# A change to a kernel

A Trainium2 kernel in raw Bass. Each change is traced through the code before it is run; then its result is given, and at the end why.

## The inputs

From the reference program:

~~~python
kernel_name = 'mk_adj_resnorm_d1_adj_r2_7bb461'
_drawn_inputs = setup_inputs
def setup_inputs(seed: int=0):
    np.random.seed(seed)
    _w = jnp.asarray
    def _rec_inputs():
        import jax
        import jax.numpy as jnp
        _gk = jax.random.key(seed)
        x = 7.22e-05 + 1 * jax.random.normal(jax.random.fold_in(_gk, 1), (16, 512, 512), jnp.float32)
        _w = (1.0 + jnp.arange(512, dtype=jnp.float32)) ** (-0.5)
        _w = _w / _w.mean()
        _pij = jnp.clip(0.0078125 * _w[:, None] * _w[None, :], 0.0, 1.0)
        _a = jax.random.uniform(jax.random.fold_in(_gk, 2), (512, 512)) < _pij
        _a = jnp.logical_or(_a, jnp.eye(512, dtype=bool))
        _af = _a.astype(jnp.float32)
        adj = _af
        return (x, adj)
    x, adj = _rec_inputs()
    def _L0_gnn_setup():
        import jax, jax.numpy as jnp
        import numpy as np
        EPS = 1e-08
        def _row_stochastic_causal(A, causal_mask):
            A = A * causal_mask
            deg = jnp.maximum(A.sum(axis=-1, keepdims=True), EPS)
            return A / deg
        key = jax.random.key(seed)
        k = jax.random.split(key, 5)
        B, N, D = (4, 1024, 512)
        s = 1.0 / np.sqrt(D)
        h = jax.random.normal(k[0], (B, N, D), dtype=jnp.float32)
        W_lang = jax.random.normal(k[1], (D, D), dtype=jnp.float32) * s
        W_grav = jax.random.normal(k[2], (D, D), dtype=jnp.float32) * s
        W_V = jax.random.normal(k[3], (D, D), dtype=jnp.float32) * s
        W_O = jax.random.normal(k[4], (D, D), dtype=jnp.float32) * s
        causal_mask = jnp.tril(jnp.ones((N, N), dtype=jnp.float32))
        gate_logit = jnp.zeros((), jnp.float32)
        log_sigma = jnp.zeros((), jnp.float32)
        return {'h': h, 'causal_mask': causal_mask, 'W_lang': W_lang, 'W_grav': W_grav, 'W_V': W_V, 'W_O': W_O, 'gate_logit': gate_logit, 'log_sigma': log_sigma}
    _L0_gnn_all = _L0_gnn_setup()
    _L0_gnn_in = {k: v for k, v in _L0_gnn_all.items() if k in ('W_lang', 'W_grav', 'W_V', 'W_O', 'gate_logit', 'log_sigma')}
    del _L0_gnn_all
    return {'x': x, 'adj': adj, 'L0_gnn_W_lang': _L0_gnn_in['W_lang'], 'L0_gnn_W_grav': _L0_gnn_in['W_grav'], 'L0_gnn_W_V': _L0_gnn_in['W_V'], 'L0_gnn_W_O': _L0_gnn_in['W_O'], 'L0_gnn_gate_logit': _L0_gnn_in['gate_logit'], 'L0_gnn_log_sigma': _L0_gnn_in['log_sigma']}
def setup_inputs(seed=0):
    import zlib
    import numpy as np
    out = dict(_drawn_inputs(seed))
    spreads = {}
    factors = {}
    for name, (base, spread) in spreads.items():
        noise = np.random.default_rng([zlib.crc32(name.encode()), seed]).standard_normal(out[name].shape)
        drawn = base * np.exp(spread * noise) if base else spread * noise
        out[name] = jnp.asarray(drawn.astype(out[name].dtype))
    for name, factor in factors.items():
        out[name] = (out[name] * factor).astype(out[name].dtype)
    return out
~~~

## The kernel

This version passes the check below. Parts that the changes do not touch are left out, as marked.

~~~python
from contextlib import ExitStack
import concourse.bass as bass
from concourse import mybir
ALU = mybir.AluOpType
ACT = mybir.ActivationFunctionType
F32 = mybir.dt.float32
F32R = mybir.dt.float32r
P = 128
EPS_DEG = 1e-8
EPS_NORM = 1e-8
EPS_LN = 1e-5
RING = 4
Q = 32
WARM_UP = 10
G_BLOCKS = [(0, 1, 2), (1, 2, 3), (2, 3), (0, 3)]
OFF_BLOCKS = [(i, j) for i in range(4) for j in G_BLOCKS[i] if j != i]
START = [(kind, k) for k in range(4) for kind in ("xT", "wgT")] + [("wlT", k) for k in range(4)]
PROLOGUE = ([("zg", k) for k in range(4)] + [("zl", k) for k in range(3)] + [("wvo", k) for k in range(4)]
            + [("zl", 3)] + [("u", k) for k in range(4)])
BATCH = ([("zg", 1, 0), ("hsq", 0, 0), ("zg", 1, 1), ("zg", 1, 2), ("zg", 1, 3), ("zl", 1, 0), ("r", 0, 0),
          ("zl", 1, 1), ("zl", 1, 2), ("zl", 1, 3), ("u", 1, 0), ("u", 1, 1), ("u", 1, 2),
          ("u", 1, 3), ("out", 0, 0), ("out", 0, 1), ("out", 0, 2),
          ("out", 0, 3)])
LAST = (BATCH[:10]
        + [("u", 1, 0), ("kT", 0, 0), ("kT", 0, 1), ("out", 0, 0), ("hsq", 1, 0), ("kT", 0, 2), ("kT", 0, 3),
           ("out", 0, 1), ("out", 0, 2), ("r", 1, 0), ("u", 1, 1), ("u", 1, 2), ("u", 1, 3), ("kT", 1, 0),
           ("out", 0, 3), ("kT", 1, 1), ("out", 1, 0), ("kT", 1, 2), ("out", 1, 1), ("kT", 1, 3), ("out", 1, 2),
           ("out", 1, 3)])
SPLIT = ("zg", "zl", "u", "kT")
assert len(BATCH) % 2 == 0
def splits(tiles):
    return [t for t in tiles if t[0] in SPLIT]
class Stream:
    def __init__(self, names, tiles, split, first):
        self.place = {t: n for n, t in enumerate(names)}
        self.place_split = {t: n for n, t in enumerate(splits(names))}
        self.tiles, self.split, self.first = tiles, split, first
    def number(self, name):
        return self.tiles + self.place[name]
    def upto(self, name):
        return self.tiles + (self.place[name] + 1)
    def split_upto(self, name):
        return self.split + (self.place_split[name] + 1)
    def bank(self, name):
        return (self.first + self.place[name]) % RING
def graph_attention(nc, x, adj, w_lang, w_grav, w_v, w_o, gate_logit, log_sigma, out):
    B, N, D = x.shape
    T = N // P
    QN = P // Q
# ... lines 50 to 54 left out
    x_blocks = x.rearrange("b (c j) (k a i) -> b a j k c i", j=Q, k=T, i=Q)
    w_o_blocks = w_o.rearrange("(c j) (k a i) -> a j k c i", j=Q, k=T, i=Q)
    def natural(w):
        return w.rearrange("(t p) d -> p t d", p=P)
    with ExitStack() as ctx:
        def sb(name, shape, dt=F32):
            return ctx.enter_context(nc.sbuf_tensor(name, shape, dt))
        def sem(name):
            return ctx.enter_context(nc.semaphore(name))
        def hi_lo(name):
            return sb(name + "_hi", [P, T, D], F32R), sb(name + "_lo", [P, T, D], F32R)
        wgT, wlT, wvo = hi_lo("wgT"), hi_lo("wlT"), hi_lo("wvo")
        xT, zg, zl, kT = hi_lo("xT"), hi_lo("zg"), hi_lo("zl"), hi_lo("kT")
        u = [hi_lo("u_even"), hi_lo("u_odd")]
        xb = sb("xb", [P, T, N])
        whole = sb("whole", [P, 2, N])
        y = sb("y", [P, T, D])
        ag = sb("ag", [P, T, N])
        al = sb("al", [P, T, N])
        mask = sb("mask", [P, T, N])
        mask_r = sb("mask_r", [P, T, N])
        off = sb("off", [P, len(OFF_BLOCKS), P])
# ... lines 77 to 79 left out
        hsq = sb("hsq", [P, T])
        nsq = sb("nsq", [P, T])
# ... lines 82 to 102 left out
        g_bank = [ctx.enter_context(nc.psum_tensor(f"g_bank{i}", [P, N], F32)) for i in range(T)]
        ring = [ctx.enter_context(nc.psum_tensor(f"ring{i}", [P, N], F32)) for i in range(RING)]
        xb_loaded, y_loaded, stored = sem("xb_loaded"), sem("y_loaded"), sem("stored")
# ... lines 106 to 115 left out
        whole_transposed, whole_hi, whole_split = sem("whole_transposed"), sem("whole_hi"), sem("whole_split")
        stream_ready, hi_written, evacuated = sem("stream_ready"), sem("hi_written"), sem("evacuated")
        gg_rows, gg_diag, gg_off, gg_full = sem("gg_rows"), sem("gg_diag"), sem("gg_off"), sem("gg_full")
        gl_rows, gl_diag, gl_off, gl_full = sem("gl_rows"), sem("gl_diag"), sem("gl_off"), sem("gl_full")
# ... lines 120 to 123 left out
        al_masked, k_ready = sem("al_masked"), sem("k_ready")
        deg_step = sem("deg_step")
        DEG_G, DEG_ALL = 3, 7
        kT_turned, kT_hi_written, kT_split = sem("kT_turned"), sem("kT_hi_written"), sem("kT_split")
        bn_written, moments, var_ready, rstd_ready, y_done = (
            sem("bn_written"), sem("moments"), sem("var_ready"), sem("rstd_ready"), sem("y_done"))
        block = ctx.enter_context(nc.Block())
        def all_batches(engine, batch, last_two):
            per, per_split = len(BATCH), len(splits(BATCH))
            with engine.Fori(0, (B - 2) // 2) as pair:
                for parity in range(2):
                    b = pair * 2 + parity
                    batch(b, parity, Stream(BATCH, b * per + n_pro, b * per_split + n_pro, parity * per % RING))
            b = B - 2
            last_two(b, Stream(LAST, b * per + n_pro, b * per_split + n_pro, 0))
        @block.sync
        def _(sp):
            def load_blocks(tile, blocks, loaded):
                for a in range(QN):
                    sp.dma_start(tile[a * Q:(a + 1) * Q, :, :].rearrange("j k (c i) -> j k c i", i=Q),
                                 blocks[a]).then_inc(loaded, 16)
            def store_rows(b, rows=y):
                for i in range(T):
                    sp.wait_ge(y_done, b * T + (i + 1))
                    sp.dma_start(out_rows[b][i], rows[:, i, :]).then_inc(stored, 16)
            def load_residual(b):
                sp.wait_ge(stored, b * (16 * T))
                sp.dma_start(y[:, :, :], x_rows[b]).then_inc(y_loaded, 16)
            for k in range(T):
                sp.dma_start(y[:, :, k * P:(k + 1) * P], x_rows[0][:, :, k * P:(k + 1) * P])\
                    .then_inc(x0_loaded[k], 16)
            sp.dma_start(wl_nat[:, :, :], natural(w_lang)).then_inc(wl_loaded, 16)
            sp.dma_start(wv_nat[:, :, :], natural(w_v)).then_inc(wv_loaded, 16)
            load_blocks(wo_blocks, w_o_blocks, wo_loaded)
            sp.dma_start(gate_in, gate_logit.to_broadcast([P, 1])).then_inc(scalars_loaded, 16)
            sp.dma_start(sig_in, log_sigma.to_broadcast([P, 1])).then_inc(scalars_loaded, 16)
            sp.dma_start(mask[:, :, :], natural(adj)).then_inc(adj_loaded, 16)
            sp.wait_ge(wv_split, T)
            load_blocks(xb, x_blocks[1], xb_loaded)
            def batch(b, parity, stream):
                sp.wait_ge(whole_transposed, b * T + 2 * T)
                load_blocks(xb, x_blocks[b + 2], xb_loaded)
                store_rows(b)
                load_residual(b + 1)
            def last_two(b, stream):
                sp.wait_ge(whole_transposed, b * T + 2 * T)
                sp.dma_start(y_last[:, :, :], x_rows[b + 1]).then_inc(y_last_loaded, 16)
                store_rows(b)
                store_rows(b + 1, y_last)
            all_batches(sp, batch, last_two)
            sp.wait_ge(stored, 16 * T * B)
        @block.tensor
        def _(pe):
            def claim_bank(n):
                if not isinstance(n, int) or n >= RING:
                    pe.wait_ge(evacuated, n - (RING - 1))
            def transposed(bank, blocks):
                for j, blk in enumerate(blocks):
                    last = nc.tensor.transpose(bank[:, j * P:(j + 1) * P], blk, ident[:, :])
                return last
# ... lines 184 to 188 left out
            def product(psum, left, right):
                for k in range(T):
                    last = product_step(psum, left, right, k)
                return last
            def column_block(pair, i):
                return lambda k: tuple(t[:, k, i * P:(i + 1) * P] for t in pair)
            def whole_row(pair):
                return lambda k: tuple(t[:, k, :] for t in pair)
            def project(bank, kind, i):
                if kind == "zg":
                    last = product(bank[:, :], column_block(wgT, i), whole_row(xT))
                elif kind == "zl":
                    last = product(bank[:, :], column_block(wlT, i), whole_row(xT))
                else:
                    last = product(bank[:, :], column_block(xT, i), whole_row(wvo))
                last.then_inc(stream_ready, 1)
# ... lines 205 to 211 left out
            def mirror(full):
                for s, (i, j) in enumerate(OFF_BLOCKS):
                    last = nc.tensor.transpose(g_bank[j][:, i * P:(i + 1) * P], off[:, s, :], ident[:, :])
                last.then_inc(full, 1)
# ... lines 216 to 262 left out
            class Steps:
                def __init__(self, b, stream):
                    self.b, self.stream = b, stream
                def begin(self, name):
                    claim_bank(self.stream.number(name))
                    return ring[self.stream.bank(name)]
                def gram_g(self, db, row_tiles=range(T)):
                    for i in row_tiles:
                        gram_row(zg, i, gg_rows)
                def gram_l(self, db):
                    for i in range(T):
                        pe.wait_ge(exp_arg, (self.b + db) * T + (i + 1))
                        gram_row(zl, i, gl_rows)
                def mirror_g(self, db):
                    pe.wait_ge(gg_off, (self.b + db) * T + T)
                    mirror(gg_full)
                    pe.wait_ge(hsq_widened, (self.b + db) + 1)
                    self.column_as_rows("hsq", db, hsq_wide)
                def mirror_l(self, db):
                    pe.wait_ge(gl_off, (self.b + db) * T + T)
                    mirror(gl_full)
                def r_as_rows(self, db):
                    pe.wait_ge(r_widened, (self.b + db) + 1)
                    self.column_as_rows("r", db, r_wide)
                def column_as_rows(self, kind, db, wide):
                    bank = self.begin((kind, db, 0))
                    nc.tensor.transpose(bank[:, 0:P], wide[:, :, :].rearrange("p s t -> p (s t)"), ident[:, :])\
                        .then_inc(stream_ready, 1)
                def project(self, kind, i):
                    bank = self.begin((kind, 1, i))
                    if (kind, i) == ("zg", 0):
                        pe.wait_ge(whole_split, self.b * T + 2 * T)
                    project(bank, kind, i)
                def transpose_k(self, db, i):
                    bank = self.begin(("kT", db, i))
                    pe.wait_ge(k_ready, (self.b + db) * T + (i + 1))
                    transposed(bank, [al[:, i, j * P:(j + 1) * P] for j in range(T)]).then_inc(stream_ready, 1)
                def transpose_whole_k(self):
                    for i in range(T):
                        pe.wait_ge(k_ready, self.b * T + (i + 1))
                        transposed(g_bank[i], [al[:, i, j * P:(j + 1) * P] for j in range(T)]).then_inc(kT_turned, 1)
                def aggregate(self, db, i, parity):
                    bank = self.begin(("out", db, i))
                    if ("kT", db, i) in self.stream.place:
                        pe.wait_ge(evacuated, self.stream.upto(("kT", db, i)))
                    else:
                        pe.wait_ge(kT_split, self.b * T + (i + 1))
                    kT_i = [t[:, i, :].rearrange("p (k n) -> p k n", n=P) for t in kT]
                    product(bank[:, :], lambda k: tuple(t[:, k, :] for t in kT_i), whole_row(u[parity]))\
                        .then_inc(stream_ready, 1)
            def batch(b, parity, stream):
                s = Steps(b, stream)
                s.gram_g(0)
                s.project("zg", 0)
                s.mirror_g(0)
                for i in range(1, T):
                    s.project("zg", i)
                s.gram_l(0)
                s.project("zl", 0)
                s.mirror_l(0)
                s.r_as_rows(0)
                for i in range(1, T):
                    s.project("zl", i)
                for i in range(3):
                    s.project("u", i)
                s.transpose_whole_k()
                s.project("u", 3)
                for i in range(T):
                    s.aggregate(0, i, parity)
            def last_two(b, stream):
                s = Steps(b, stream)
                s.gram_g(0)
                s.project("zg", 0)
                s.mirror_g(0)
                for i in range(1, T):
                    s.project("zg", i)
                s.gram_l(0)
                s.project("zl", 0)
                s.mirror_l(0)
                s.r_as_rows(0)
                for i in range(1, T):
                    s.project("zl", i)
                s.project("u", 0)
                pe.wait_ge(evacuated, stream.upto(("zg", 1, T - 1)))
                pe.wait_ge(al_masked, b * T + T)
                s.gram_g(1, range(T - 1))
                s.transpose_k(0, 0)
                s.gram_g(1, [T - 1])
                s.transpose_k(0, 1)
                s.aggregate(0, 0, 0)
                s.mirror_g(1)
                s.transpose_k(0, 2)
                s.transpose_k(0, 3)
                s.aggregate(0, 1, 0)
                s.gram_l(1)
                s.aggregate(0, 2, 0)
                s.r_as_rows(1)
                s.mirror_l(1)
                s.project("u", 1)
                s.project("u", 2)
                s.project("u", 3)
                s.transpose_k(1, 0)
                s.aggregate(0, 3, 0)
                s.transpose_k(1, 1)
                pe.wait_ge(evacuated, stream.upto(("u", 1, T - 1)))
                for i in range(T):
                    s.aggregate(1, i, 1)
                    if i + 2 < T:
                        s.transpose_k(1, i + 2)
            all_batches(pe, batch, last_two)
        @block.scalar
        def _(act):
# ... lines 375 to 379 left out
            def split_hi(bank, ready, pair, i):
                act.wait_ge(stream_ready, ready)
                nc.scalar.activation(pair[0][:, i, :], bank[:, :], ACT.Copy).then_inc(hi_written, 1)
            def whole_hi_part(b, k, pair):
                act.wait_ge(whole_transposed, b * T + (k + 1))
                nc.scalar.activation(pair[0][:, k, :], whole[:, k % 2, :], ACT.Copy).then_inc(whole_hi, 1)
# ... lines 386 to 404 left out
            class Steps:
                def __init__(self, b, stream):
                    self.b, self.stream = b, stream
                def hi(self, kind, db, i, pair):
                    name = (kind, db, i)
                    split_hi(ring[self.stream.bank(name)], self.stream.upto(name), pair, i)
                def hi_k(self, i):
                    act.wait_ge(kT_turned, self.b * T + (i + 1))
                    nc.scalar.activation(kT[0][:, i, :], g_bank[i][:, :], ACT.Copy).then_inc(kT_hi_written, 1)
                def copy_off(self, db, diag_read, done, row_tiles=range(T)):
                    for i in row_tiles:
                        mine = [s for s, (a, _) in enumerate(OFF_BLOCKS) if a == i]
                        j0 = OFF_BLOCKS[mine[0]][1]
                        act.wait_ge(diag_read, (self.b + db) * T + (i + 1))
                        nc.scalar.activation(off[:, mine[0]:mine[-1] + 1, :],
                                             g_bank[i][:, j0 * P:(j0 + len(mine)) * P]
                                             .rearrange("p (c n) -> p c n", n=P), ACT.Copy).then_inc(done, 1)
                def widen(self, db, ready, count, col, wide, done):
                    act.wait_ge(ready, count)
                    nc.scalar.activation(wide[:, :, :], col[:, :].unsqueeze(1).to_broadcast([P, P // T, T]),
                                         ACT.Copy).then_inc(done, 1)
                def widen_hsq(self, db):
                    self.widen(db, gg_diag, (self.b + db) * T + T, hsq, hsq_wide, hsq_widened)
                def widen_r(self, db):
                    self.widen(db, r_ready, (self.b + db) + 1, r, r_wide, r_widened)
                def exp(self, db, i):
                    act.wait_ge(exp_arg, (self.b + db) * T + (i + 1))
                    nc.scalar.activation(ag[:, i, :], ag[:, i, :], ACT.Exp, scale=inv_sigma2).then_inc(exp_done, 1)
                def scale_ag(self, db):
                    act.wait_ge(deg_step, (self.b + db) * DEG_ALL + DEG_G)
                    for i in range(T):
                        nc.scalar.activation(ag[:, i, :], ag[:, i, :], ACT.Copy, scale=scale_g[:, i:i + 1])\
                            .then_inc(ag_scaled, 1)
            def until_zl(s):
                s.copy_off(0, gg_diag, gg_off)
                s.widen_hsq(0)
                s.hi("zg", 1, 0, zg)
                s.exp(0, 0)
                s.hi("zg", 1, 1, zg)
                s.exp(0, 1)
                s.exp(0, 2)
                s.hi("zg", 1, 2, zg)
                s.exp(0, 3)
                s.hi("zg", 1, 3, zg)
                s.copy_off(0, gl_diag, gl_off)
                s.widen_r(0)
                s.hi("zl", 1, 0, zl)
                s.hi("zl", 1, 1, zl)
                s.scale_ag(0)
                s.hi("zl", 1, 2, zl)
                s.hi("zl", 1, 3, zl)
            def batch(b, parity, stream):
                s = Steps(b, stream)
                until_zl(s)
                for i in range(3):
                    s.hi("u", 1, i, u[1 - parity])
                for i in range(T):
                    s.hi_k(i)
                s.hi("u", 1, 3, u[1 - parity])
                for k in range(T):
                    whole_hi_part(b + 2, k, xT)
            def last_two(b, stream):
                s = Steps(b, stream)
                until_zl(s)
                s.hi("u", 1, 0, u[1])
                s.copy_off(1, gg_diag, gg_off, range(T - 1))
                s.hi("kT", 0, 0, kT)
                s.copy_off(1, gg_diag, gg_off, [T - 1])
                s.widen_hsq(1)
                s.hi("kT", 0, 1, kT)
                s.hi("kT", 0, 2, kT)
                s.hi("kT", 0, 3, kT)
                for i in range(T):
                    s.exp(1, i)
                s.copy_off(1, gl_diag, gl_off)
                s.widen_r(1)
                s.scale_ag(1)
                s.hi("u", 1, 1, u[1])
                s.hi("u", 1, 2, u[1])
                s.hi("u", 1, 3, u[1])
                s.hi("kT", 1, 0, kT)
                for i in range(1, T):
                    s.hi("kT", 1, i, kT)
            all_batches(act, batch, last_two)
        @block.vector
        def _(dve):
            def split_lo(bank, hi_count, pair, i):
                dve.wait_ge(hi_written, hi_count)
                nc.vector.tensor_tensor(pair[1][:, i, :], bank[:, :], pair[0][:, i, :].bitcast(F32),
                                        ALU.subtract).then_inc(evacuated, 1)
# ... lines 495 to 500 left out
            def whole_lo_part(b, k, pair):
                dve.wait_ge(whole_hi, b * T + (k + 1))
                nc.vector.tensor_tensor(pair[1][:, k, :], whole[:, k % 2, :], pair[0][:, k, :].bitcast(F32),
                                        ALU.subtract).then_inc(whole_split, 1)
            def x_transpose(b, k):
                if k == 0:
                    dve.wait_ge(xb_loaded, b * (16 * QN))
                whole_transpose(b, k, xb)
# ... lines 509 to 543 left out
            class Steps:
                def __init__(self, b, stream):
                    self.b, self.stream = b, stream
                def rows(self, db, i):
                    return (self.b + db) * T + (i + 1)
                def lo(self, kind, db, i, pair):
                    name = (kind, db, i)
                    split_lo(ring[self.stream.bank(name)], self.stream.split_upto(name), pair, i)
                def lo_k(self, i):
                    dve.wait_ge(kT_hi_written, self.rows(0, i))
                    nc.vector.tensor_tensor(kT[1][:, i, :], g_bank[i][:, :], kT[0][:, i, :].bitcast(F32),
                                            ALU.subtract).then_inc(kT_split, 1)
                def diagonals(self, db, rows_done, factor, col, done, row_tiles=range(T)):
                    for i in row_tiles:
                        dve.wait_ge(rows_done, self.rows(db, i))
                        nc.vector.scalar_tensor_tensor(
                            out=diag_out[:, i, :], in0=g_bank[i][:, i * P:(i + 1) * P], scalar=factor,
                            in1=ident[:, :], op0=ALU.mult, op1=ALU.mult, accum_out=col[:, i:i + 1])\
                            .then_inc(done, 1)
                def repeat_row(self, kind, db):
                    bank = ring[self.stream.bank((kind, db, 0))]
                    dve.wait_ge(stream_ready, self.stream.upto((kind, db, 0)))
                    nc.vector.memset(wait_carrier[:, ("hsq", "r").index(kind)], 0.0)
                    for t in range(T):
                        last = nc.vector.stream_shuffle(row[:, t * P:(t + 1) * P], bank[:, 0:P], [t] * Q)
                    last.then_inc(evacuated, 1)
                def exponent(self, db, i):
                    nc.vector.scalar_tensor_tensor(
                        out=ag[:, i, :], in0=g_bank[i][:, :], scalar=hsq[:, i:i + 1], in1=row[:, :],
                        op0=ALU.subtract, op1=ALU.subtract).then_inc(exp_arg, 1)
                def exponents_row(self, db):
                    self.repeat_row("hsq", db)
                    dve.wait_ge(gg_full, (self.b + db) + 1)
                    dve.wait_ge(evacuated, self.stream.upto(("hsq", db, 0)))
                def mask_ag(self, db, i):
                    dve.wait_ge(exp_done, self.rows(db, i))
                    nc.vector.scalar_tensor_tensor(
                        out=ag[:, i, :], in0=ag[:, i, :], scalar=1.0, in1=mask[:, i, :],
                        op0=ALU.min, op1=ALU.mult, accum_out=sum_g[:, i:i + 1]).then_inc(ag_masked, 1)
                def scale_of_ag(self, db):
                    dve.wait_ge(ag_masked, self.rows(db, T - 1))
                    step = (self.b + db) * DEG_ALL
                    nc.vector.tensor_scalar_max(deg[:, 0, :], sum_g[:, :], EPS_DEG).then_inc(deg_step, 1)
                    dve.wait_ge(deg_step, step + 1)
                    nc.vector.reciprocal(deg[:, 1, :], deg[:, 0, :]).then_inc(deg_step, 1)
                    dve.wait_ge(deg_step, step + 2)
                    nc.vector.tensor_scalar_mul(scale_g[:, :], deg[:, 1, :], w_g).then_inc(deg_step, 1)
                def clamp_norms(self, db):
                    dve.wait_ge(gl_diag, self.rows(db, T - 1))
                    nc.vector.tensor_scalar_max(nsq_max[:, :], nsq[:, :], EPS_NORM * EPS_NORM)\
                        .then_inc(r_clamped, 1)
                def scale_first_mask(self, db):
                    dve.wait_ge(evacuated, self.stream.upto(("r", db, 0)))
                    nc.vector.tensor_tensor(mask_r[:, 0, :], mask[:, 0, :], row[:, :], ALU.mult)\
                        .then_inc(first_mask_r_ready, 1)
                def mask_al(self, db, i):
                    if i == 0:
                        dve.wait_ge(gl_full, (self.b + db) + 1)
                    if db == 0:
                        dve.wait_ge(mask_r_ready, self.rows(0, i))
                    elif i == 0:
                        dve.wait_ge(first_mask_r_ready, 1)
                    else:
                        dve.wait_ge(mask_r_ready, (self.b + db) * T + i)
                    nc.vector.scalar_tensor_tensor(
                        out=al[:, i, :], in0=g_bank[i][:, :], scalar=0.0, in1=mask_r[:, i, :],
                        op0=ALU.max, op1=ALU.mult, accum_out=sum_l[:, i:i + 1]).then_inc(al_masked, 1)
                def scale_of_al(self, db, first=0, end=T, earlier=0):
                    dve.wait_ge(al_masked, self.rows(db, end - 1))
                    step = (self.b + db) * DEG_ALL + (earlier * (DEG_ALL - DEG_G))
                    c = slice(first, end)
                    nc.vector.tensor_tensor(deg[:, 2, c], sum_l[:, c], r[:, c], ALU.mult).then_inc(deg_step, 1)
                    dve.wait_ge(deg_step, step + 4)
                    nc.vector.tensor_scalar_max(deg[:, 3, c], deg[:, 2, c], EPS_DEG).then_inc(deg_step, 1)
                    dve.wait_ge(deg_step, step + 5)
                    nc.vector.reciprocal(deg[:, 4, c], deg[:, 3, c]).then_inc(deg_step, 1)
                    dve.wait_ge(deg_step, step + 6)
                    nc.vector.scalar_tensor_tensor(out=scale_l[:, c], in0=deg[:, 4, c], scalar=w_l, in1=r[:, c],
                                                   op0=ALU.mult, op1=ALU.mult).then_inc(deg_step, 1)
                    dve.wait_ge(deg_step, step + 7)
                def combine(self, db, i):
                    dve.wait_ge(ag_scaled, self.rows(db, i))
                    nc.vector.scalar_tensor_tensor(
                        out=al[:, i, :], in0=al[:, i, :], scalar=scale_l[:, i:i + 1], in1=ag[:, i, :],
                        op0=ALU.mult, op1=ALU.add).then_inc(k_ready, 1)
                def y(self, db):
                    return y_last if db else y
                def residual(self, db, i):
                    name, y_b = ("out", db, i), self.y(db)
                    if i == 0:
                        if db:
                            dve.wait_ge(y_last_loaded, 16)
                        else:
                            dve.wait_ge(y_loaded, self.b * 16)
                    dve.wait_ge(stream_ready, self.stream.upto(name))
                    nc.vector.tensor_tensor(y_b[:, i, :], ring[self.stream.bank(name)][:, :], y_b[:, i, :], ALU.add)\
                        .then_inc(evacuated, 1)
                def row_sums(self, db, i):
                    y_b = self.y(db)
                    dve.wait_ge(evacuated, self.stream.upto(("out", db, i)))
                    nc.vector.bn_stats(bn[:, i, :], y_b[:, i, :]).then_inc(bn_written, 1)
                def statistics(self, db, i):
                    dve.wait_ge(mask_ready, 1)
                    dve.wait_ge(bn_written, self.rows(db, i))
                    nc.vector.bn_aggr(mv[:, i, :], bn[:, i, :]).then_inc(moments, 1)
                    dve.wait_ge(moments, self.rows(db, i))
                    nc.vector.tensor_scalar_add(var_eps[:, i:i + 1], mv[:, i, 1:2], EPS_LN).then_inc(var_ready, 1)
                def normalise(self, db, i):
                    dve.wait_ge(rstd_ready, self.rows(db, i))
                    nc.vector.tensor_scalar(self.y(db)[:, i, :], self.y(db)[:, i, :], mv[:, i, 0:1], rstd[:, i:i + 1],
                                            ALU.subtract, ALU.mult).then_inc(y_done, 1)
            def until_zl(s):
                s.diagonals(0, gg_rows, 0.5, hsq, gg_diag)
                s.lo("zg", 1, 0, zg)
                s.exponents_row(0)
                for i in range(T):
                    s.exponent(0, i)
                s.lo("zg", 1, 1, zg)
                s.mask_ag(0, 0)
                s.mask_ag(0, 1)
                s.lo("zg", 1, 2, zg)
                s.mask_ag(0, 2)
                s.lo("zg", 1, 3, zg)
                s.mask_ag(0, 3)
                s.scale_of_ag(0)
                s.diagonals(0, gl_rows, 1.0, nsq, gl_diag)
                s.clamp_norms(0)
                s.lo("zl", 1, 0, zl)
                s.repeat_row("r", 0)
                s.lo("zl", 1, 1, zl)
                s.lo("zl", 1, 2, zl)
                s.mask_al(0, 0)
                s.mask_al(0, 1)
                s.lo("zl", 1, 3, zl)
                s.mask_al(0, 2)
                s.mask_al(0, 3)
                s.scale_of_al(0)
            def batch(b, parity, stream):
                s = Steps(b, stream)
                u_next = u[1 - parity]
                until_zl(s)
                s.lo("u", 1, 0, u_next)
                s.combine(0, 0)
                s.combine(0, 1)
                s.lo("u", 1, 1, u_next)
                s.combine(0, 2)
                s.combine(0, 3)
                s.lo("u", 1, 2, u_next)
                for i in range(T):
                    s.lo_k(i)
                s.lo("u", 1, 3, u_next)
                x_transpose(b + 2, 0)
                for i in range(T):
                    if i + 1 < T:
                        x_transpose(b + 2, i + 1)
                    whole_lo_part(b + 2, i, xT)
                    s.residual(0, i)
                    s.row_sums(0, i)
                    s.statistics(0, i)
                    if i:
                        s.normalise(0, i - 1)
                s.normalise(0, T - 1)
            def last_two(b, stream):
                s = Steps(b, stream)
                until_zl(s)
                s.lo("u", 1, 0, u[1])
                for i in range(T):
                    s.combine(0, i)
                s.diagonals(1, gg_rows, 0.5, hsq, gg_diag, range(T - 1))
# ... lines 713 to 788 left out
            def inverse_norms(b):
                pool.wait_ge(r_clamped, b + 1)
                nc.gpsimd.tensor_tensor(r[:, :], nsq_max[:, :], neg_half[:, :], ALU.pow).then_inc(r_ready, 1)
# ... lines 792 to 801 left out
            def batch(b, parity, stream):
                inverse_norms(b)
                scale_mask(stream, 0)
                inverse_deviations(b)
            def last_two(b, stream):
                inverse_norms(b)
                scale_mask(stream, 0)
                inverse_deviations(b, range(2))
                inverse_norms(b + 1)
                scale_mask(stream, 1, first=1)
                inverse_deviations(b, [2, 3])
                inverse_deviations(b + 1)
            all_batches(pool, batch, last_two)
_INS = ["x", "adj", "L0_gnn_W_lang", "L0_gnn_W_grav", "L0_gnn_W_V", "L0_gnn_W_O", "L0_gnn_gate_logit",
        "L0_gnn_log_sigma"]
def kernel(**inputs):
# ... lines 818 to 823 left out
    for name in _INS:
# ... lines 825 to 828 left out
        args.append(nc.dram_tensor(f"in_{name}_dram", a.shape, _mybir.dt.from_np(a.dtype), kind="ExternalInput").ap())
    shape = arrays["in_x_dram"].shape
    args.append(nc.dram_tensor("out_0_dram", shape, _mybir.dt.float32, kind="ExternalOutput").ap())
# ... lines 832 to 835 left out
~~~

## The check

Each version is built for the chip and then run in the instruction-level simulator with its race detector on. The run must end, and the outputs must be finite and agree with the reference within bounds. A version can fail by a data race, a semaphore race, a deadlock, NaN or inf, wrong values, a read of memory that it has not written, or a refusal by the build. The simulator fills memory that was never written with NaN and refuses most reads of bytes that still belong to an earlier tile.

## Change 1, to the kernel above

~~~diff
--- before.py
+++ after.py
@@ -18,16 +18,14 @@
 PROLOGUE = ([("zg", k) for k in range(4)] + [("zl", k) for k in range(3)] + [("wvo", k) for k in range(4)]
             + [("zl", 3)] + [("u", k) for k in range(4)])
 BATCH = ([("zg", 1, 0), ("hsq", 0, 0), ("zg", 1, 1), ("zg", 1, 2), ("zg", 1, 3), ("zl", 1, 0), ("r", 0, 0),
-          ("zl", 1, 1), ("zl", 1, 2), ("zl", 1, 3), ("u", 1, 0), ("u", 1, 1), ("u", 1, 2),
-          ("u", 1, 3), ("out", 0, 0), ("out", 0, 1), ("out", 0, 2),
-          ("out", 0, 3)])
+          ("zl", 1, 1), ("zl", 1, 2), ("zl", 1, 3), ("u", 1, 0), ("u", 1, 1), ("u", 1, 2), ("u", 1, 3)]
+         + [("out", 0, i) for i in range(4)])
 LAST = (BATCH[:10]
         + [("u", 1, 0), ("kT", 0, 0), ("kT", 0, 1), ("out", 0, 0), ("hsq", 1, 0), ("kT", 0, 2), ("kT", 0, 3),
            ("out", 0, 1), ("out", 0, 2), ("r", 1, 0), ("u", 1, 1), ("u", 1, 2), ("u", 1, 3), ("kT", 1, 0),
            ("out", 0, 3), ("kT", 1, 1), ("out", 1, 0), ("kT", 1, 2), ("out", 1, 1), ("kT", 1, 3), ("out", 1, 2),
            ("out", 1, 3)])
 SPLIT = ("zg", "zl", "u", "kT")
-assert len(BATCH) % 2 == 0
 def splits(tiles):
     return [t for t in tiles if t[0] in SPLIT]
 class Stream:
@@ -124,9 +122,20 @@
         al_masked, k_ready = sem("al_masked"), sem("k_ready")
         deg_step = sem("deg_step")
         DEG_G, DEG_ALL = 3, 7
-        kT_turned, kT_hi_written, kT_split = sem("kT_turned"), sem("kT_hi_written"), sem("kT_split")
         bn_written, moments, var_ready, rstd_ready, y_done = (
             sem("bn_written"), sem("moments"), sem("var_ready"), sem("rstd_ready"), sem("y_done"))
+        k_blocks = sem("k_blocks")
+        k_stored = sem("k_stored")
+        k_loaded = sem("k_loaded")
+        kT_hi_written = sem("kT_hi_written")
+        kT_split = sem("kT_split")
+        off_stored = sem("off_stored")
+        off_loaded = sem("off_loaded")
+        k_turned = nc.dram_tensor("k_turned", [T, P, N], F32).ap()
+        k_by_part = k_turned.rearrange("t (b j) (d r) -> t d j b r", j=Q, d=QN)
+        off_turned = nc.dram_tensor("off_turned", [2, P, len(OFF_BLOCKS) * P], F32).ap()
+        off_by_part = off_turned.rearrange("g (b j) (d r) -> g d j b r", j=Q, d=QN)
+        off_wide = off[:, :, :].rearrange("p s n -> p (s n)")
         block = ctx.enter_context(nc.Block())
         def all_batches(engine, batch, last_two):
             per, per_split = len(BATCH), len(splits(BATCH))
@@ -160,17 +169,51 @@
             sp.dma_start(mask[:, :, :], natural(adj)).then_inc(adj_loaded, 16)
             sp.wait_ge(wv_split, T)
             load_blocks(xb, x_blocks[1], xb_loaded)
-            def batch(b, parity, stream):
-                sp.wait_ge(whole_transposed, b * T + 2 * T)
-                load_blocks(xb, x_blocks[b + 2], xb_loaded)
+            def turn_off(which, b, rows_done):
+                g = ("g", "l").index(which)
+                sp.wait_ge(rows_done, b * T + T)
+                sp.dma_start(off_turned[g], off_wide).then_inc(off_stored, 16)
+                sp.wait_ge(off_stored, b * 32 + (g + 1) * 16)
+                for d in range(QN):
+                    sp.dma_start(off_wide[d * Q:(d + 1) * Q, :].rearrange("j (b r) -> j b r", b=QN),
+                                 off_by_part[g, d]).then_inc(off_loaded, 16)
+            def turn_k(b):
+                for i in range(T):
+                    sp.wait_ge(k_blocks, b * T + (i + 1))
+                    sp.dma_start(k_turned[i], ag[:, i, :]).then_inc(k_stored, 16)
+                    if i:
+                        fetch_k(b, i - 1)
+                fetch_k(b, T - 1)
+            def fetch_k(b, i):
+                sp.wait_ge(k_stored, b * (16 * T) + 16 * (i + 1))
+                for d in range(QN):
+                    sp.dma_start(al[d * Q:(d + 1) * Q, i, :].rearrange("j (b r) -> j b r", b=QN),
+                                 k_by_part[i, d]).then_inc(k_loaded, 16)
+            def load_x(b):
+                sp.wait_ge(whole_transposed, b * T)
+                load_blocks(xb, x_blocks[b], xb_loaded)
+            def turns(b, residual=True):
+                turn_off("g", b, gg_off)
+                if residual:
+                    load_residual(b)
+                turn_off("l", b, gl_off)
+                turn_k(b)
+            def batch(b):
+                load_x(b + 3)
                 store_rows(b)
-                load_residual(b + 1)
+                turns(b + 1)
             def last_two(b, stream):
                 sp.wait_ge(whole_transposed, b * T + 2 * T)
                 sp.dma_start(y_last[:, :, :], x_rows[b + 1]).then_inc(y_last_loaded, 16)
                 store_rows(b)
                 store_rows(b + 1, y_last)
-            all_batches(sp, batch, last_two)
+            load_x(2)
+            turns(0, residual=False)
+            with sp.Fori(0, B - 3) as step:
+                batch(step)
+            store_rows(B - 3)
+            load_residual(B - 2)
+            last_two(B - 2, None)
             sp.wait_ge(stored, 16 * T * B)
         @block.tensor
         def _(pe):
@@ -276,6 +319,8 @@
                 def mirror_g(self, db):
                     pe.wait_ge(gg_off, (self.b + db) * T + T)
                     mirror(gg_full)
+                    self.hsq_as_rows(db)
+                def hsq_as_rows(self, db):
                     pe.wait_ge(hsq_widened, (self.b + db) + 1)
                     self.column_as_rows("hsq", db, hsq_wide)
                 def mirror_l(self, db):
@@ -297,16 +342,12 @@
                     bank = self.begin(("kT", db, i))
                     pe.wait_ge(k_ready, (self.b + db) * T + (i + 1))
                     transposed(bank, [al[:, i, j * P:(j + 1) * P] for j in range(T)]).then_inc(stream_ready, 1)
-                def transpose_whole_k(self):
-                    for i in range(T):
-                        pe.wait_ge(k_ready, self.b * T + (i + 1))
-                        transposed(g_bank[i], [al[:, i, j * P:(j + 1) * P] for j in range(T)]).then_inc(kT_turned, 1)
-                def aggregate(self, db, i, parity):
+                def aggregate(self, db, i, parity, by_dma=False):
                     bank = self.begin(("out", db, i))
-                    if ("kT", db, i) in self.stream.place:
+                    if by_dma:
+                        pe.wait_ge(kT_split, self.b * T + (i + 1))
+                    else:
                         pe.wait_ge(evacuated, self.stream.upto(("kT", db, i)))
-                    else:
-                        pe.wait_ge(kT_split, self.b * T + (i + 1))
                     kT_i = [t[:, i, :].rearrange("p (k n) -> p k n", n=P) for t in kT]
                     product(bank[:, :], lambda k: tuple(t[:, k, :] for t in kT_i), whole_row(u[parity]))\
                         .then_inc(stream_ready, 1)
@@ -314,21 +355,18 @@
                 s = Steps(b, stream)
                 s.gram_g(0)
                 s.project("zg", 0)
-                s.mirror_g(0)
+                s.hsq_as_rows(0)
                 for i in range(1, T):
                     s.project("zg", i)
                 s.gram_l(0)
                 s.project("zl", 0)
-                s.mirror_l(0)
                 s.r_as_rows(0)
                 for i in range(1, T):
                     s.project("zl", i)
-                for i in range(3):
+                for i in range(T):
                     s.project("u", i)
-                s.transpose_whole_k()
-                s.project("u", 3)
-                for i in range(T):
-                    s.aggregate(0, i, parity)
+                for i in range(T):
+                    s.aggregate(0, i, parity, by_dma=True)
             def last_two(b, stream):
                 s = Steps(b, stream)
                 s.gram_g(0)
@@ -409,8 +447,10 @@
                     name = (kind, db, i)
                     split_hi(ring[self.stream.bank(name)], self.stream.upto(name), pair, i)
                 def hi_k(self, i):
-                    act.wait_ge(kT_turned, self.b * T + (i + 1))
-                    nc.scalar.activation(kT[0][:, i, :], g_bank[i][:, :], ACT.Copy).then_inc(kT_hi_written, 1)
+                    act.wait_ge(k_loaded, self.b * (16 * QN * T) + (16 * QN) * (i + 1))
+                    nc.scalar.activation(kT[0][:, i, :].rearrange("p (k b i) -> p k b i", k=T, i=Q),
+                                         al[:, i, :].rearrange("p (b k i) -> p k b i", k=T, i=Q), ACT.Copy)\
+                        .then_inc(kT_hi_written, 1)
                 def copy_off(self, db, diag_read, done, row_tiles=range(T)):
                     for i in row_tiles:
                         mine = [s for s, (a, _) in enumerate(OFF_BLOCKS) if a == i]
@@ -419,6 +459,16 @@
                         nc.scalar.activation(off[:, mine[0]:mine[-1] + 1, :],
                                              g_bank[i][:, j0 * P:(j0 + len(mine)) * P]
                                              .rearrange("p (c n) -> p c n", n=P), ACT.Copy).then_inc(done, 1)
+                def copy_mirrors(self, which, done):
+                    act.wait_ge(off_loaded, self.b * (32 * QN) + (16 * QN) * (("g", "l").index(which) + 1))
+                    mirrored = off_wide.rearrange("p (b s i) -> p s b i", b=QN, i=Q)
+                    for j in (1, 2, 3, 0):
+                        mine = [s for s, (_, c) in enumerate(OFF_BLOCKS) if c == j]
+                        i0 = OFF_BLOCKS[mine[0]][0]
+                        last = nc.scalar.activation(
+                            g_bank[j][:, i0 * P:(i0 + len(mine)) * P].rearrange("p (s b i) -> p s b i", b=QN, i=Q),
+                            mirrored[:, mine[0]:mine[-1] + 1, :, :], ACT.Copy)
+                    last.then_inc(done, 1)
                 def widen(self, db, ready, count, col, wide, done):
                     act.wait_ge(ready, count)
                     nc.scalar.activation(wide[:, :, :], col[:, :].unsqueeze(1).to_broadcast([P, P // T, T]),
@@ -435,34 +485,44 @@
                     for i in range(T):
                         nc.scalar.activation(ag[:, i, :], ag[:, i, :], ACT.Copy, scale=scale_g[:, i:i + 1])\
                             .then_inc(ag_scaled, 1)
-            def until_zl(s):
-                s.copy_off(0, gg_diag, gg_off)
+            def until_zl(s, by_dma=False):
+                if not by_dma:
+                    s.copy_off(0, gg_diag, gg_off)
                 s.widen_hsq(0)
                 s.hi("zg", 1, 0, zg)
+                if by_dma:
+                    s.copy_mirrors("g", gg_full)
+                    s.hi("zg", 1, 1, zg)
                 s.exp(0, 0)
-                s.hi("zg", 1, 1, zg)
+                if not by_dma:
+                    s.hi("zg", 1, 1, zg)
                 s.exp(0, 1)
                 s.exp(0, 2)
                 s.hi("zg", 1, 2, zg)
                 s.exp(0, 3)
                 s.hi("zg", 1, 3, zg)
-                s.copy_off(0, gl_diag, gl_off)
+                if not by_dma:
+                    s.copy_off(0, gl_diag, gl_off)
                 s.widen_r(0)
                 s.hi("zl", 1, 0, zl)
+                if by_dma:
+                    s.copy_mirrors("l", gl_full)
                 s.hi("zl", 1, 1, zl)
                 s.scale_ag(0)
                 s.hi("zl", 1, 2, zl)
                 s.hi("zl", 1, 3, zl)
             def batch(b, parity, stream):
                 s = Steps(b, stream)
-                until_zl(s)
+                until_zl(s, by_dma=True)
                 for i in range(3):
                     s.hi("u", 1, i, u[1 - parity])
-                for i in range(T):
-                    s.hi_k(i)
+                s.hi_k(0)
                 s.hi("u", 1, 3, u[1 - parity])
+                s.hi_k(1)
                 for k in range(T):
                     whole_hi_part(b + 2, k, xT)
+                    if k + 2 < T:
+                        s.hi_k(k + 2)
             def last_two(b, stream):
                 s = Steps(b, stream)
                 until_zl(s)
@@ -549,17 +609,19 @@
                 def lo(self, kind, db, i, pair):
                     name = (kind, db, i)
                     split_lo(ring[self.stream.bank(name)], self.stream.split_upto(name), pair, i)
-                def lo_k(self, i):
-                    dve.wait_ge(kT_hi_written, self.rows(0, i))
-                    nc.vector.tensor_tensor(kT[1][:, i, :], g_bank[i][:, :], kT[0][:, i, :].bitcast(F32),
-                                            ALU.subtract).then_inc(kT_split, 1)
-                def diagonals(self, db, rows_done, factor, col, done, row_tiles=range(T)):
+                def diagonals(self, db, rows_done, factor, col, done, row_tiles=range(T), turned=None):
                     for i in row_tiles:
                         dve.wait_ge(rows_done, self.rows(db, i))
                         nc.vector.scalar_tensor_tensor(
                             out=diag_out[:, i, :], in0=g_bank[i][:, i * P:(i + 1) * P], scalar=factor,
                             in1=ident[:, :], op0=ALU.mult, op1=ALU.mult, accum_out=col[:, i:i + 1])\
                             .then_inc(done, 1)
+                        if turned is not None:
+                            mine = [s for s, (a, _) in enumerate(OFF_BLOCKS) if a == i]
+                            j0 = OFF_BLOCKS[mine[0]][1]
+                            nc.vector.transpose(
+                                off_wide.rearrange("p (d s i) -> p s d i", d=QN, i=Q)[:, mine[0]:mine[-1] + 1],
+                                g_bank[i][:, j0 * P:(j0 + len(mine)) * P]).then_inc(turned, 1)
                 def repeat_row(self, kind, db):
                     bank = ring[self.stream.bank((kind, db, 0))]
                     dve.wait_ge(stream_ready, self.stream.upto((kind, db, 0)))
@@ -573,6 +635,8 @@
                         op0=ALU.subtract, op1=ALU.subtract).then_inc(exp_arg, 1)
                 def exponents_row(self, db):
                     self.repeat_row("hsq", db)
+                    self.exponents_full(db)
+                def exponents_full(self, db):
                     dve.wait_ge(gg_full, (self.b + db) + 1)
                     dve.wait_ge(evacuated, self.stream.upto(("hsq", db, 0)))
                 def mask_ag(self, db, i):
@@ -626,6 +690,16 @@
                     nc.vector.scalar_tensor_tensor(
                         out=al[:, i, :], in0=al[:, i, :], scalar=scale_l[:, i:i + 1], in1=ag[:, i, :],
                         op0=ALU.mult, op1=ALU.add).then_inc(k_ready, 1)
+                def turn_k(self, i):
+                    dve.wait_ge(k_ready, self.rows(0, i))
+                    nc.vector.transpose(ag[:, i, :].rearrange("p (d k i) -> p k d i", d=QN, i=Q), al[:, i, :])\
+                        .then_inc(k_blocks, 1)
+                def lo_k(self, i):
+                    dve.wait_ge(kT_hi_written, self.rows(0, i))
+                    nc.vector.tensor_tensor(kT[1][:, i, :].rearrange("p (k b i) -> p k b i", k=T, i=Q),
+                                            al[:, i, :].rearrange("p (b k i) -> p k b i", k=T, i=Q),
+                                            kT[0][:, i, :].bitcast(F32).rearrange("p (k b i) -> p k b i", k=T, i=Q),
+                                            ALU.subtract).then_inc(kT_split, 1)
                 def y(self, db):
                     return y_last if db else y
                 def residual(self, db, i):
@@ -652,13 +726,14 @@
                     dve.wait_ge(rstd_ready, self.rows(db, i))
                     nc.vector.tensor_scalar(self.y(db)[:, i, :], self.y(db)[:, i, :], mv[:, i, 0:1], rstd[:, i:i + 1],
                                             ALU.subtract, ALU.mult).then_inc(y_done, 1)
-            def until_zl(s):
-                s.diagonals(0, gg_rows, 0.5, hsq, gg_diag)
+            def until_zl(s, by_dma=False):
+                s.diagonals(0, gg_rows, 0.5, hsq, gg_diag, turned=gg_off if by_dma else None)
                 s.lo("zg", 1, 0, zg)
-                s.exponents_row(0)
+                s.repeat_row("hsq", 0)
+                s.lo("zg", 1, 1, zg)
+                s.exponents_full(0)
                 for i in range(T):
                     s.exponent(0, i)
-                s.lo("zg", 1, 1, zg)
                 s.mask_ag(0, 0)
                 s.mask_ag(0, 1)
                 s.lo("zg", 1, 2, zg)
@@ -666,39 +741,45 @@
                 s.lo("zg", 1, 3, zg)
                 s.mask_ag(0, 3)
                 s.scale_of_ag(0)
-                s.diagonals(0, gl_rows, 1.0, nsq, gl_diag)
+                s.diagonals(0, gl_rows, 1.0, nsq, gl_diag, turned=gl_off if by_dma else None)
                 s.clamp_norms(0)
                 s.lo("zl", 1, 0, zl)
                 s.repeat_row("r", 0)
                 s.lo("zl", 1, 1, zl)
-                s.lo("zl", 1, 2, zl)
                 s.mask_al(0, 0)
                 s.mask_al(0, 1)
-                s.lo("zl", 1, 3, zl)
+                s.lo("zl", 1, 2, zl)
                 s.mask_al(0, 2)
                 s.mask_al(0, 3)
                 s.scale_of_al(0)
             def batch(b, parity, stream):
                 s = Steps(b, stream)
                 u_next = u[1 - parity]
-                until_zl(s)
+                until_zl(s, by_dma=True)
+                s.combine(0, 0)
+                s.lo("zl", 1, 3, zl)
+                s.turn_k(0)
+                s.combine(0, 1)
                 s.lo("u", 1, 0, u_next)
-                s.combine(0, 0)
-                s.combine(0, 1)
-                s.lo("u", 1, 1, u_next)
+                s.turn_k(1)
                 s.combine(0, 2)
                 s.combine(0, 3)
+                s.turn_k(2)
+                s.turn_k(3)
+                s.lo("u", 1, 1, u_next)
                 s.lo("u", 1, 2, u_next)
-                for i in range(T):
-                    s.lo_k(i)
+                s.lo_k(0)
+                x_transpose(b + 2, 0)
                 s.lo("u", 1, 3, u_next)
-                x_transpose(b + 2, 0)
+                s.lo_k(1)
                 for i in range(T):
                     if i + 1 < T:
                         x_transpose(b + 2, i + 1)
                     whole_lo_part(b + 2, i, xT)
                     s.residual(0, i)
                     s.row_sums(0, i)
+                    if i + 2 < T:
+                        s.lo_k(i + 2)
                     s.statistics(0, i)
                     if i:
                         s.normalise(0, i - 1)
@@ -706,6 +787,7 @@
             def last_two(b, stream):
                 s = Steps(b, stream)
                 until_zl(s)
+                s.lo("zl", 1, 3, zl)
                 s.lo("u", 1, 0, u[1])
                 for i in range(T):
                     s.combine(0, i)
~~~

### Trace

1. Hunks in order.
- `BATCH` is respelled with the same 18 names; an assert goes.
- New semaphores `k_blocks`, `k_stored`, `k_loaded`, `off_stored`, `off_loaded`; new DRAM scratch `k_turned`, `off_turned`; `off_wide` views `off`.
- SP: `turn_off`, `turn_k`, `fetch_k`, `load_x`, `turns`; a loop of B - 3 trips.
- PE: no mirror and no K transposes in `batch`; `aggregate` takes `by_dma`.
- ACT: `hi_k` reads `al`; `copy_mirrors` writes `g_bank`; `until_zl` reordered.
- DVE: block transposes into `off` and `ag`, `lo_k` from `al`, moved `lo` calls.

2. Ring order. DVE evacuates zg0, hsq, zg1, zg2, zg3, zl0, r, zl1, zl2, then in `batch` zl3 (after `combine(0, 0)`), u0, u1, u2, u3, outs. In `last_two` zl3 stands before u0. Both match the name lists, so `evacuated` counts keep their meaning. u0 has place 10 and `claim_bank` needs places 0 to 6 evacuated, r being the last: no circle with the late zl3. u3 needs places 0 to 9, so zl3, which needs only `combine(0, 0)` and `hi` zl3. Closed.

3. SP trips, B = 16. `load_x(2)` waits `whole_transposed` 8, as before. Trip 0: `load_x(3)` waits 12, met by the transposes of batch index 2, done in batch 0. Trip 12: `load_x(15)`, `store_rows(12)`, `turns(13)`. Afterwards `store_rows(13)`, `load_residual(14)`, `last_two(14)`. PE's 7 pairs run batches 0 to 13, and `turns` covers 0 to 13. `y_loaded` gets one 16 for each of 1 to 14. Could `load_x(b + 3)` block what DVE needs for its transposes? The residuals interleaved there need `y_loaded` of b, issued within `turns(b)`, earlier. Closed.

4. Mirror indices. `OFF_BLOCKS` is (0,1),(0,2),(1,2),(1,3),(2,3),(3,0). `copy_mirrors` takes j=1: s 0, i0 0; j=2: s 1-2, i0 0; j=3: s 3-4, i0 1; j=0: s 5, i0 3. These are just the missing blocks. The 32×32 transpose puts G[a·32+i, d·32+r] at partition a·32+r, free (d, s, i); `off_by_part` moves partition b·32+j, group d to partition d·32+j, group b. The result at (p, b, s, i) is G_s[b·32+i, p], the transposed block. Values are right. The same exchange in `turn_k` gives `al` in (b k i) order, and `hi_k` and `lo_k` reorder it to (k b i). Right.

5. Hazards on `off` and `g_bank`. `copy_mirrors("g")` writes after `off_loaded`, itself after all four DVE `gg_off` increments, so the bank reads are over. The DVE writes of `off` for l wait `gl_rows`, which PE reaches after `exp_arg`, and `exponent` follows `gg_full`. `off_stored` has one store in flight at a wait: b·32 + 16, then + 32. `off_loaded` is waited for only at whole groups of four DMAs (64, 128), and the next group starts only after ACT's wait has been passed. Closed.

6. Engine rules. ACT writes fp32 to PSUM, a 4-byte dtype, which the Trainium skill allows in its PSUM page. DVE transposes read one PSUM input. `lo_k` has two SBUF inputs, both starting at partition 0. Whether the builder accepts a two-dimensional input with a four-dimensional output for `nc.vector.transpose` is not printed; no verdict rests on it.

7. `ag` and `al` reuse. `turn_k(i)` on DVE writes `ag[:, i, :]` after waiting `k_ready`, raised by the `combine` that read it. The fetch into `al[:, i, :]` comes after `k_blocks`, raised by the read of `al`. The next batch's writes to them come after `lo_k`. Ordered, if the DMA waits mean what they count.

8. Do they? `turn_k(b)`, b = 0:
- i = 0: wait `k_blocks` 1; store 0 starts, `.then_inc(k_stored, 16)`; no fetch.
- i = 1: wait `k_blocks` 2; store 1 starts on the same semaphore; then `fetch_k(0, 0)` runs `sp.wait_ge(k_stored, 0 + 16)`.

Nothing between the two starts waits for store 0 to land: `k_blocks` 2 comes from DVE, which does not depend on `k_stored` within this pair. So at the wait for 16, both stores may be in flight, and together they can add 32. The Trainium skill's DMA page says each completion is up to 16 separate +1 writes from engines that finish independently, and that a wait for 16·(k+1) can pass on early increments of the next DMA on one semaphore. Sixteen may be, say, 10 from store 0 and 6 from store 1.

9. Does any later line close it? The SP wait itself is the only gate before the fetch of `k_by_part[0, d]`. Sharing the SP queue does not help: the page says completion is not FIFO for an issuing engine. i = 2 repeats it: store 2 is issued, and the wait for 32 may be met with store 1 incomplete. i = 3 likewise, at 48. Only the final `fetch_k(b, T - 1)` waits for the full 64. The suspicion stands.

10. `k_loaded` has the same form. Each `fetch_k` starts four DMAs, 64 in all. `hi_k(0)` on ACT waits 64, `hi_k(1)` 128. SP issues the fetch for row 1 without waiting for the row 0 fetch to land; the store wait concerns another semaphore. The 64 can therefore include increments of row 1's DMAs while part of row 0 is still coming, and ACT could read `al` of the old layout. A second instance.

11. Contrast with the waits kept by the kernel: `xb_loaded` is waited for at whole 64s with one load set in flight, `stored` at whole 64s, and column pieces of x in the first batch have separate `x0_loaded[k]`. None of those relies on a partial count of DMAs in flight together.

12. Deadlock, briefly. ACT's `hi_k(0)` needs SP's fetch after store 1, hence DVE's `turn_k(1)`, which follows `lo` u0 only. ACT does `hi` u0 to u2 before `hi_k(0)`, and their banks need at most zl2. `hi_k(k + 2)` follows `whole_hi_part(k)`, and DVE supplies `x_transpose` 0 and 1 before `lo_k(2)`. No circle.

13. Weighing. Layouts, counts and slot order hold. The certain weak point, on every batch beginning with batch 0, is `sp.wait_ge(k_stored, ...)` with a second store outstanding, followed by `k_loaded`. Stale data or a data race would be consequences; the wait that mixed increments can meet comes first. The forecast is a report of a semaphore race at `k_stored`, with a detector that models DMA increments as indivisible and ordered as the way it could pass.

Verdict before the run: it fails with a semaphore race (chance of passing: 14 in 100).

### Result

The version failed with a semaphore race.

~~~text
SemaphoreRace: SP (I-94) waits for semaphore $162 k_stored >= 16, which can be met by SP (I-90) (incremented it to 16) and also by SP (I-92) (incremented it to 32): on hardware the wait may pass after either.
~~~

## Trying a fix

Step 8 found this: SP (I-90) and SP (I-92) are stores 0 and 1 of `turn_k`, and SP (I-94) is the wait in `fetch_k(0, 0)` for `k_stored` 16. Each row needs its own counter, for `k_loaded` too. Separately, ACT's `exp(0, 0)` must not precede `hi` zg1 in `last_two`.

~~~diff
--- before.py
+++ after.py
@@ -126,6 +126,6 @@
             sem("bn_written"), sem("moments"), sem("var_ready"), sem("rstd_ready"), sem("y_done"))
         k_blocks = sem("k_blocks")
-        k_stored = sem("k_stored")
-        k_loaded = sem("k_loaded")
+        k_stored = [sem(f"k_stored{i}") for i in range(T)]
+        k_loaded = [sem(f"k_loaded{i}") for i in range(T)]
         kT_hi_written = sem("kT_hi_written")
         kT_split = sem("kT_split")
@@ -181,13 +181,13 @@
                 for i in range(T):
                     sp.wait_ge(k_blocks, b * T + (i + 1))
-                    sp.dma_start(k_turned[i], ag[:, i, :]).then_inc(k_stored, 16)
+                    sp.dma_start(k_turned[i], ag[:, i, :]).then_inc(k_stored[i], 16)
                     if i:
                         fetch_k(b, i - 1)
                 fetch_k(b, T - 1)
             def fetch_k(b, i):
-                sp.wait_ge(k_stored, b * (16 * T) + 16 * (i + 1))
+                sp.wait_ge(k_stored[i], b * 16 + 16)
                 for d in range(QN):
                     sp.dma_start(al[d * Q:(d + 1) * Q, i, :].rearrange("j (b r) -> j b r", b=QN),
-                                 k_by_part[i, d]).then_inc(k_loaded, 16)
+                                 k_by_part[i, d]).then_inc(k_loaded[i], 16)
             def load_x(b):
                 sp.wait_ge(whole_transposed, b * T)
@@ -448,5 +448,5 @@
                     split_hi(ring[self.stream.bank(name)], self.stream.upto(name), pair, i)
                 def hi_k(self, i):
-                    act.wait_ge(k_loaded, self.b * (16 * QN * T) + (16 * QN) * (i + 1))
+                    act.wait_ge(k_loaded[i], self.b * (16 * QN) + 16 * QN)
                     nc.scalar.activation(kT[0][:, i, :].rearrange("p (k b i) -> p k b i", k=T, i=Q),
                                          al[:, i, :].rearrange("p (b k i) -> p k b i", k=T, i=Q), ACT.Copy)\
@@ -493,8 +493,6 @@
                 if by_dma:
                     s.copy_mirrors("g", gg_full)
-                    s.hi("zg", 1, 1, zg)
+                s.hi("zg", 1, 1, zg)
                 s.exp(0, 0)
-                if not by_dma:
-                    s.hi("zg", 1, 1, zg)
                 s.exp(0, 1)
                 s.exp(0, 2)
~~~

Each row counter gains 16 or 64 a batch, and its next increment follows the wait through `lo_k` and `k_blocks`. The ACT edit breaks a hidden circle: DVE's `lo` zg1 precedes `exponent`, while ACT put `exp(0, 0)` before `hi` zg1 in `last_two`. Six more semaphores should fit. The risk left is in unprinted lines and in the four-dimensional outputs of `nc.vector.transpose`, so passing is likely but not sure. Chance of passing: 80 in 100.

The patched version passed the check.

The pass bears out per-row `k_stored[i]` and `k_loaded[i]`, though it was not run on a chip. They cure the partial counts and keep a store in flight beside its neighbour. No run tested the ACT hunk alone: no message showed the circle in `last_two`, which rests on the printed lines. "Must not" holds only with DVE's changed order; restoring that order for `last_two` would serve too. In the default path the patch gives up `exp(0, 0)` before `hi` zg1.

## Why change 1 failed

The deciding rule is in the Trainium skill's DMA page: a DMA's engines post their increments independently, so two DMAs in flight on one semaphore can fill a count before the earlier one has landed. Before the change, K in `batch` went through PE and `g_bank`, with no DMA.

By that page a chip could be harmed: the fetch could read part of `k_turned[0]` before it landed. Not run on a chip.

The second fault, seen in the code and in no message, follows another rule: two in-order engines stop when each waits for something that the other issues behind its own wait. The change moved `s.lo("zg", 1, 1, zg)` before the exponents on DVE for every batch, but moved `s.hi("zg", 1, 1, zg)` on ACT only under `by_dma`, which `last_two` does not set. The old DVE order, with `exponent` first, had kept the two in step.

The trace in hindsight. The forecast was right. Step 8 decided it, and step 9 rightly finds no other gate.

False: step 6, "DVE transposes read one PSUM input": `turn_k`'s transpose reads `al[:, i, :]` in SBUF; only the one in `diagonals` reads `g_bank`. Step 12, "follows `lo` u0 only": both combines, `lo` zl3 and `turn_k(0)` also stand before `turn_k(1)`. Step 13, "on every batch": `turn_k` runs for 0 to 13, not 14 and 15.

Missed: steps 2 and 12 looked for circles around the late zl3 and `hi_k`, but not around zg1 in `last_two`, so step 12's "No circle" holds for the parts it checks but not for the whole kernel. By the printed lines that circle would have stopped the run once the races were gone; no run shows it.

Step 10's second instance, `k_loaded`, is not in the message; the patched version mends it too. That version leaves the transposes and layouts as they were, so its pass settles step 6's builder doubt and supports step 4.

To carry over. When a change pipelines DMAs so that the next is issued before the wait for the previous one, check whether both raise the same semaphore; a partial count then does not show which has landed. A wait for only some of them needs a separate semaphore for each in-flight slot; a wait for the full count of all that are in flight may share one. When it reorders a step on one engine, check every path of the partner engine for the matching order.
